# Per-stream addressing in the two-stream walk: repetition counters rebased by stream, setup loop names changed, and the top-two routine given its stream

A Trainium2 kernel in raw Bass, reviewed for correctness before it was run.

## The reference

~~~python
import numpy as np
import jax
import jax.numpy as jnp
def _softmax(x, axis=-1):
    return jax.nn.softmax(x, axis=axis)
def _gelu(x):
    return jax.nn.gelu(x, approximate=True)
def _silu(x):
    return jax.nn.silu(x)
def _sigmoid(x):
    return jax.nn.sigmoid(x)
def _layernorm(x, axis=-1, eps=1e-05):
    m = jnp.mean(x, axis=axis, keepdims=True)
    v = jnp.var(x, axis=axis, keepdims=True)
    return (x - m) / jnp.sqrt(v + eps)
def _scatter_add(tgt, idx, src, axis=0):
    return tgt.at[idx].add(src)
def _segment_sum(src, seg, n):
    return jax.ops.segment_sum(src, seg, n)
kernel_name = 'mk_macaron_d2_jaxref_r8_346f69'
def setup_inputs(seed: int=0):
    np.random.seed(seed)
    _w = jnp.asarray
    def _L0_attn_setup():
        import jax, jax.numpy as jnp
        import numpy as np
        import math
        DK = 128
        key = jax.random.key(seed)
        k1, k2 = jax.random.split(key)
        x = jax.random.normal(k1, (4, 256, 128), dtype=jnp.float32)
        W = jax.random.normal(k2, (128, 3 * DK), dtype=jnp.float32) * (1.0 / math.sqrt(128))
        b = jnp.zeros((3 * DK,), dtype=jnp.float32)
        return {'x': x, 'W': W, 'b': b}
    _L0_attn_in = _L0_attn_setup()
    def _L0_ffn_setup():
        import jax, jax.numpy as jnp
        import numpy as np
        D_MODEL = 128
        N_EXPERTS = 8
        TOP_K = 2
        key = jax.random.key(seed)
        ks = jax.random.split(key, 8)
        d, e = (D_MODEL, N_EXPERTS)
        s = 1.0 / np.sqrt(d)
        return {'x': jax.random.normal(ks[0], (4, 256, d), dtype=jnp.float32), 'W_gate': jax.random.uniform(ks[1], (d, e), jnp.float32, -s, s), 'b_gate': jax.random.uniform(ks[2], (e,), jnp.float32, -s, s), 'W1': jax.random.uniform(ks[3], (e, d, d), jnp.float32, -s, s), 'b1': jax.random.uniform(ks[4], (e, d), jnp.float32, -s, s), 'W2': jax.random.uniform(ks[5], (e, d, d), jnp.float32, -s, s), 'b2': jax.random.uniform(ks[6], (e, d), jnp.float32, -s, s)}
    _L0_ffn_in = _L0_ffn_setup()
    def _L1_attn_setup():
        import jax, jax.numpy as jnp
        import numpy as np
        B, S, D = (4, 512, 128)
        key = jax.random.key(seed)
        kx, kq, kk, kv, kp = jax.random.split(key, 5)
        scale = 1.0 / np.sqrt(D)
        return {'x': jax.random.normal(kx, (B, S, D), dtype=jnp.float32), 'Wq': jax.random.normal(kq, (D, D), dtype=jnp.float32) * scale, 'Wk': jax.random.normal(kk, (D, D), dtype=jnp.float32) * scale, 'Wv': jax.random.normal(kv, (D, D), dtype=jnp.float32) * scale, 'P': jax.random.normal(kp, (D, D), dtype=jnp.float32) * scale}
    _L1_attn_in = _L1_attn_setup()
    def _L1_ffn_setup():
        import jax, jax.numpy as jnp
        import numpy as np
        DIM = 128
        N_HEADS = 16
        N_KV_HEADS = 4
        HEAD_DIM = DIM // N_HEADS
        N_REP = N_HEADS // N_KV_HEADS
        N_EXPERTS = 4
        TOP_K = 2
        HIDDEN = 3 * DIM
        EPS = 1.1920928955078125e-07
        def _rmsnorm(x, g):
            var = jnp.mean(jnp.square(x), axis=-1, keepdims=True)
            return x * jax.lax.rsqrt(var + EPS) * g
        def _rotate_half(x):
            x1, x2 = jnp.split(x, 2, axis=-1)
            return jnp.concatenate([-x2, x1], axis=-1)
        def _rope_tables(S):
            inv_freq = 1.0 / 10000.0 ** (jnp.arange(0, HEAD_DIM, 2, dtype=jnp.float32) / HEAD_DIM)
            freqs = jnp.arange(S, dtype=jnp.float32)[:, None] * inv_freq[None, :]
            emb = jnp.concatenate([freqs, freqs], axis=-1)
            return (jnp.cos(emb), jnp.sin(emb))
        def _attention(x, wq, wk, wv, wo):
            B, S, D = x.shape
            q = (x @ wq).reshape(B, S, N_HEADS, HEAD_DIM).transpose(0, 2, 1, 3)
            k = (x @ wk).reshape(B, S, N_KV_HEADS, HEAD_DIM).transpose(0, 2, 1, 3)
            v = (x @ wv).reshape(B, S, N_KV_HEADS, HEAD_DIM).transpose(0, 2, 1, 3)
            cos, sin = _rope_tables(S)
            q = q * cos + _rotate_half(q) * sin
            k = k * cos + _rotate_half(k) * sin
            k = jnp.repeat(k, N_REP, axis=1)
            v = jnp.repeat(v, N_REP, axis=1)
            scores = jnp.einsum('bhqd,bhkd->bhqk', q, k) / jnp.sqrt(jnp.float32(HEAD_DIM))
            causal = jnp.tril(jnp.ones((S, S), dtype=bool))
            scores = jnp.where(causal, scores, -jnp.inf)
            attn = jax.nn.softmax(scores, axis=-1)
            out = jnp.einsum('bhqk,bhkd->bhqd', attn, v)
            return out.transpose(0, 2, 1, 3).reshape(B, S, D) @ wo
        def _moe(x, gate, w1, w2, w3):
            B, S, D = x.shape
            xf = x.reshape(-1, D)
            probs = jax.nn.softmax(xf @ gate, axis=-1)
            w, idx = jax.lax.top_k(probs, TOP_K)
            w = w / jnp.sum(w, axis=-1, keepdims=True)
            oh = jax.nn.one_hot(idx, N_EXPERTS, dtype=xf.dtype)
            comb = jnp.einsum('nk,nke->ne', w, oh)
            out = jnp.zeros_like(xf)
            for e in range(N_EXPERTS):
                h = jax.nn.silu(xf @ w1[e]) * (xf @ w3[e])
                out = out + comb[:, e:e + 1] * (h @ w2[e])
            return out.reshape(B, S, D)
        key = jax.random.key(seed)
        ks = jax.random.split(key, 12)
        s = 0.02
        B, S = (2, 256)
        return {'x': jax.random.normal(ks[0], (B, S, DIM), jnp.float32), 'g1': jnp.ones((DIM,), jnp.float32), 'g2': jnp.ones((DIM,), jnp.float32), 'wq': jax.random.normal(ks[1], (DIM, N_HEADS * HEAD_DIM), jnp.float32) * s, 'wk': jax.random.normal(ks[2], (DIM, N_KV_HEADS * HEAD_DIM), jnp.float32) * s, 'wv': jax.random.normal(ks[3], (DIM, N_KV_HEADS * HEAD_DIM), jnp.float32) * s, 'wo': jax.random.normal(ks[4], (N_HEADS * HEAD_DIM, DIM), jnp.float32) * s, 'gate': jax.random.normal(ks[5], (DIM, N_EXPERTS), jnp.float32) * s, 'w1': jax.random.normal(ks[6], (N_EXPERTS, DIM, HIDDEN), jnp.float32) * s, 'w2': jax.random.normal(ks[7], (N_EXPERTS, HIDDEN, DIM), jnp.float32) * s, 'w3': jax.random.normal(ks[8], (N_EXPERTS, DIM, HIDDEN), jnp.float32) * s}
    _L1_ffn_in = _L1_ffn_setup()
    _d = {'L0_attn_x': _L0_attn_in['x'], 'L0_attn_W': _L0_attn_in['W'], 'L0_attn_b': _L0_attn_in['b'], 'L0_ffn_W_gate': _L0_ffn_in['W_gate'], 'L0_ffn_b_gate': _L0_ffn_in['b_gate'], 'L0_ffn_W1': _L0_ffn_in['W1'], 'L0_ffn_b1': _L0_ffn_in['b1'], 'L0_ffn_W2': _L0_ffn_in['W2'], 'L0_ffn_b2': _L0_ffn_in['b2'], 'L1_attn_Wq': _L1_attn_in['Wq'], 'L1_attn_Wk': _L1_attn_in['Wk'], 'L1_attn_Wv': _L1_attn_in['Wv'], 'L1_attn_P': _L1_attn_in['P'], 'L1_ffn_g1': _L1_ffn_in['g1'], 'L1_ffn_g2': _L1_ffn_in['g2'], 'L1_ffn_wq': _L1_ffn_in['wq'], 'L1_ffn_wk': _L1_ffn_in['wk'], 'L1_ffn_wv': _L1_ffn_in['wv'], 'L1_ffn_wo': _L1_ffn_in['wo'], 'L1_ffn_gate': _L1_ffn_in['gate'], 'L1_ffn_w1': _L1_ffn_in['w1'], 'L1_ffn_w2': _L1_ffn_in['w2'], 'L1_ffn_w3': _L1_ffn_in['w3']}
    _x0 = _d['L0_attn_x']
    _d['L0_attn_x'] = jax.random.normal(jax.random.fold_in(jax.random.key(seed), 1), (16, 512, 128), dtype=_x0.dtype)
    del _x0
    return _d
def reference(L0_attn_x, L0_attn_W, L0_attn_b, L0_ffn_W_gate, L0_ffn_b_gate, L0_ffn_W1, L0_ffn_b1, L0_ffn_W2, L0_ffn_b2, L1_attn_Wq, L1_attn_Wk, L1_attn_Wv, L1_attn_P, L1_ffn_g1, L1_ffn_g2, L1_ffn_wq, L1_ffn_wk, L1_ffn_wv, L1_ffn_wo, L1_ffn_gate, L1_ffn_w1, L1_ffn_w2, L1_ffn_w3):
    def _L0_attn_ref(x, W, b):
        import jax, jax.numpy as jnp
        import numpy as np
        import math
        DK = 128
        qkv = jnp.einsum('btc,cd->btd', x, W) + b
        q, k, v = jnp.split(qkv, 3, axis=-1)
        scale = 1.0 / math.sqrt(DK)
        weights = jnp.einsum('btc,bTc->btT', q, k) * scale
        T = weights.shape[-1]
        mask = jnp.tril(jnp.ones((T, T), dtype=jnp.float32))
        logits = jnp.where(mask == 0, jnp.float32(-9000000000000000.0), weights)
        attention = jax.nn.softmax(logits, axis=-1)
        values = jnp.einsum('btT,bTc->btc', attention, v)
        return values
    def _L0_ffn_ref(x, W_gate, b_gate, W1, b1, W2, b2):
        import jax, jax.numpy as jnp
        import numpy as np
        D_MODEL = 128
        N_EXPERTS = 8
        TOP_K = 2
        B, T, d = x.shape
        xf = x.reshape(-1, d)
        scores = xf @ W_gate + b_gate
        topk_val, topk_idx = jax.lax.top_k(scores, TOP_K)
        onehot = jax.nn.one_hot(topk_idx, N_EXPERTS, dtype=xf.dtype)
        w = jnp.einsum('nk,nke->ne', topk_val, onehot)
        h = jax.nn.relu(jnp.einsum('nd,edh->neh', xf, W1) + b1)
        y = jnp.einsum('neh,ehd->ned', h, W2) + b2
        out = jnp.einsum('ned,ne->nd', y, w)
        return out.reshape(B, T, d)
    def _L1_attn_ref(x, Wq, Wk, Wv, P):
        import jax, jax.numpy as jnp
        import numpy as np
        B, S, D = (4, 512, 128)
        Q = jnp.einsum('bsd,dk->bsk', x, Wq)
        K = jnp.einsum('bsd,dk->bsk', x, Wk)
        V = jnp.einsum('bsd,dv->bsv', x, Wv)
        scores = jnp.einsum('bsk,btk->bst', Q, K)
        context = jnp.einsum('bst,btv->bsv', scores, V)
        return x + jnp.einsum('bsv,vo->bso', context, P)
    def _L1_ffn_ref(x, g1, g2, wq, wk, wv, wo, gate, w1, w2, w3):
        import jax, jax.numpy as jnp
        import numpy as np
        DIM = 128
        N_HEADS = 16
        N_KV_HEADS = 4
        HEAD_DIM = DIM // N_HEADS
        N_REP = N_HEADS // N_KV_HEADS
        N_EXPERTS = 4
        TOP_K = 2
        HIDDEN = 3 * DIM
        EPS = 1.1920928955078125e-07
        def _rmsnorm(x, g):
            var = jnp.mean(jnp.square(x), axis=-1, keepdims=True)
            return x * jax.lax.rsqrt(var + EPS) * g
        def _rotate_half(x):
            x1, x2 = jnp.split(x, 2, axis=-1)
            return jnp.concatenate([-x2, x1], axis=-1)
        def _rope_tables(S):
            inv_freq = 1.0 / 10000.0 ** (jnp.arange(0, HEAD_DIM, 2, dtype=jnp.float32) / HEAD_DIM)
            freqs = jnp.arange(S, dtype=jnp.float32)[:, None] * inv_freq[None, :]
            emb = jnp.concatenate([freqs, freqs], axis=-1)
            return (jnp.cos(emb), jnp.sin(emb))
        def _attention(x, wq, wk, wv, wo):
            B, S, D = x.shape
            q = (x @ wq).reshape(B, S, N_HEADS, HEAD_DIM).transpose(0, 2, 1, 3)
            k = (x @ wk).reshape(B, S, N_KV_HEADS, HEAD_DIM).transpose(0, 2, 1, 3)
            v = (x @ wv).reshape(B, S, N_KV_HEADS, HEAD_DIM).transpose(0, 2, 1, 3)
            cos, sin = _rope_tables(S)
            q = q * cos + _rotate_half(q) * sin
            k = k * cos + _rotate_half(k) * sin
            k = jnp.repeat(k, N_REP, axis=1)
            v = jnp.repeat(v, N_REP, axis=1)
            scores = jnp.einsum('bhqd,bhkd->bhqk', q, k) / jnp.sqrt(jnp.float32(HEAD_DIM))
            causal = jnp.tril(jnp.ones((S, S), dtype=bool))
            scores = jnp.where(causal, scores, -jnp.inf)
            attn = jax.nn.softmax(scores, axis=-1)
            out = jnp.einsum('bhqk,bhkd->bhqd', attn, v)
            return out.transpose(0, 2, 1, 3).reshape(B, S, D) @ wo
        def _moe(x, gate, w1, w2, w3):
            B, S, D = x.shape
            xf = x.reshape(-1, D)
            probs = jax.nn.softmax(xf @ gate, axis=-1)
            w, idx = jax.lax.top_k(probs, TOP_K)
            w = w / jnp.sum(w, axis=-1, keepdims=True)
            oh = jax.nn.one_hot(idx, N_EXPERTS, dtype=xf.dtype)
            comb = jnp.einsum('nk,nke->ne', w, oh)
            out = jnp.zeros_like(xf)
            for e in range(N_EXPERTS):
                h = jax.nn.silu(xf @ w1[e]) * (xf @ w3[e])
                out = out + comb[:, e:e + 1] * (h @ w2[e])
            return out.reshape(B, S, D)
        x = x + _attention(_rmsnorm(x, g1), wq, wk, wv, wo)
        x = x + _moe(_rmsnorm(x, g2), gate, w1, w2, w3)
        return x
    x = L0_attn_x
    x = x + 0.5 * _L0_ffn_ref(_layernorm(x, axis=-1), L0_ffn_W_gate, L0_ffn_b_gate, L0_ffn_W1, L0_ffn_b1, L0_ffn_W2, L0_ffn_b2)
    x = x + _L0_attn_ref(_layernorm(x, axis=-1), L0_attn_W, L0_attn_b)
    x = x + 0.5 * _L0_ffn_ref(_layernorm(x, axis=-1), L0_ffn_W_gate, L0_ffn_b_gate, L0_ffn_W1, L0_ffn_b1, L0_ffn_W2, L0_ffn_b2)
    x = x + 0.5 * _L1_ffn_ref(_layernorm(x, axis=-1), L1_ffn_g1, L1_ffn_g2, L1_ffn_wq, L1_ffn_wk, L1_ffn_wv, L1_ffn_wo, L1_ffn_gate, L1_ffn_w1, L1_ffn_w2, L1_ffn_w3)
    x = x + _L1_attn_ref(_layernorm(x, axis=-1), L1_attn_Wq, L1_attn_Wk, L1_attn_Wv, L1_attn_P)
    x = x + 0.5 * _L1_ffn_ref(_layernorm(x, axis=-1), L1_ffn_g1, L1_ffn_g2, L1_ffn_wq, L1_ffn_wk, L1_ffn_wv, L1_ffn_wo, L1_ffn_gate, L1_ffn_w1, L1_ffn_w2, L1_ffn_w3)
    return x
_drawn_inputs = setup_inputs
def setup_inputs(seed=0):
    import zlib
    import numpy as np
    out = dict(_drawn_inputs(seed))
    spreads = {'L0_attn_b': (0.0, 0.1), 'L1_ffn_g1': (1.0, 0.6), 'L1_ffn_g2': (1.0, 0.6)}
    factors = {'L1_ffn_wq': 8.0,
     'L1_ffn_wk': 8.0,
     'L1_ffn_wv': 8.0,
     'L1_ffn_wo': 8.0,
     'L1_ffn_gate': 8.0,
     'L1_ffn_w1': 8.0,
     'L1_ffn_w2': 8.0,
     'L1_ffn_w3': 8.0}
    for name, (base, spread) in spreads.items():
        noise = np.random.default_rng([zlib.crc32(name.encode()), seed]).standard_normal(out[name].shape)
        drawn = base * np.exp(spread * noise) if base else spread * noise
        out[name] = jnp.asarray(drawn.astype(out[name].dtype))
    for name, factor in factors.items():
        out[name] = (out[name] * factor).astype(out[name].dtype)
    return out
~~~

## The kernel before

This version read memory that it had not written, or went out of bounds:

~~~text
RuntimeError: Attempt to read data for sbuf tensor hot_0 (id: 70) accessed memory that's uninitialized
~~~

Parts that the change does not touch are left out, as marked.

~~~python
from contextlib import ExitStack
import concourse.bass as bass
from concourse import mybir
F32 = mybir.dt.float32
BF16 = mybir.dt.bfloat16
ALU = mybir.AluOpType
ACT = mybir.ActivationFunctionType
AX_X = mybir.AxisListType.X
DVE_OWN, POOL_OWN = 176, 88
P = 128
LN_EPS = 1e-5
RMS_EPS = 1.1920928955078125e-07
MASKED = -1.0e30
TAKEN = -3.0e38
class Nth:
    def __init__(self, turn, step, first):
        self.turn, self.step, self.first = turn, step, first
    def times(self, n, plus=0):
        fixed = self.first * n + plus
        if isinstance(self.turn, int):
            return self.turn * self.step * n + fixed
        return self.turn * (self.step * n) + fixed
    def is_zeroth(self):
        return isinstance(self.turn, int) and self.turn * self.step + self.first == 0
class Rises:
    def __init__(self, sem, each):
        self.sem, self.each = sem, each
    def at(self, nth, n):
        return nth.times(self.each, n)
class Own:
# ... lines 31 to 45 left out
def macaron_kernel(nc, ins, out):
    x_dram = ins["x"]
    B, S, D = x_dram.shape
    T = S // P
    NE0 = ins["W1"].shape[0]
    NE1, _, HID = ins["w1"].shape
    CH = HID // P
    NU = NE1 * CH
    H, KV = 16, 4
    REP = H // KV
    HD = D // H
    HK = HD * KV
    PART = 3
    ROWS = PART * PART * HD
    QK = ROWS + PART
    TURNS = B // 2
    assert D == P and T == 4 and HD == 8 and REP == 4 and CH == 3 and B % 2 == 0 and TURNS >= 3
    NSTACK = 2 * PART * PART
    MXU, TU, PAIRS = 11, 10, 5
    RING = 6
    RING0, RING_BANKS, AV = (0, 4), 3, (3, 7)
    S0, S1, Y0, Y1 = (0, 4), (1, 5), (2, 6), (3, 7)
    FRONT_W = [3, 3, 2]
    FFN_W = FRONT_W + [1.5] * NE0 + [2, 2, 1]
    ATTN0_W = FRONT_W + [3] + [2.0] * (T + 2)
    MOE_W = [4, 3] + FRONT_W + [2] + [1.6] * (NU + 2)
    LINEAR_W = FRONT_W + [2] * 4
    FRONT, FFN, ATTN0, MOE, LINEAR = len(FRONT_W), len(FFN_W), len(ATTN0_W), len(MOE_W), len(LINEAR_W)
    PRE_W = FRONT_W + [8, 9, 9]
    def mx_tick(g, u): return MXU * g + u
    def nmax_tick(g): return MXU * g + MXU + 1
    def t_tick(g, u): return MXU * g + MXU + 5 + u
    def av_tick(g, v): return t_tick(g, 2 * v + 1) + 2
    def oturn_tick(g): return av_tick(g, PAIRS - 1) + 1
    HEADS = oturn_tick(KV - 1) + 2
    HEADS_W = [0.9] * HEADS
    MX_AT = {mx_tick(g, u): (g, u) for g in range(KV) for u in range(MXU)}
    NMAX_AT = {nmax_tick(g): g for g in range(KV)}
    T_AT = {t_tick(g, u): (g, u) for g in range(KV) for u in range(TU)}
    AV_AT = {av_tick(g, v): (g, v) for g in range(KV) for v in range(PAIRS)}
    OTURN_AT = {oturn_tick(g): g for g in range(KV)}
    NORM_AT = {oturn_tick(g) + 1: g for g in range(KV)}
    RING_USES = []
# ... lines 89 to 95 left out
    T_UNITS = []
# ... lines 97 to 99 left out
    def pieces(unit):
# ... lines 101 to 103 left out
        if kind == "third":
            return [(0, a, 2, 2), (2 * P, a + 1, 2, 2)]
        return [(0, a, 3, 3), (P, a, 1, 1)]
    MX_UNITS = [(3, [j]) for j in range(REP)] + [(2, [j]) for j in range(REP)] + [(1, [0, 1]), (1, [2, 3]),
                                                                                (0, [0, 1, 2, 3])]
    assert len(MX_UNITS) == MXU
    with ExitStack() as ctx:
        def sb(name, shape, dt=F32):
            return ctx.enter_context(nc.sbuf_tensor(name, shape, dt))
        def pair(name, shape, dt=F32):
            return [sb(f"{name}_{s}", shape, dt) for s in range(2)]
        def rises(name, each=1):
            return [Rises(ctx.enter_context(nc.semaphore(f"{name}_{s}")), each) for s in range(2)]
        def once(name):
            return Rises(ctx.enter_context(nc.semaphore(name)), 1)
        bank = ctx.enter_context(nc.psum_tensor("bank", [P, 8, 512], F32))
# ... lines 120 to 141 left out
        AT = sb("AT", [P, P])
        C = sb("C", [P, P])
        gain = sb("gain", [P, 2])
        mproj = sb("mproj", [P, 2 * P + 3 * HK])
        wo = sb("wo", [P, P])
        gate = sb("gate", [P, NE1])
        w13 = sb("w13", [P, 2, NE1, HID])
        w2 = sb("w2", [P, NE1, CH, P])
        w_q, w_qs = mproj[:, 0:P], mproj[:, P:2 * P]
        w_kk = mproj[:, 2 * P:2 * P + 2 * HK]
        w_v = mproj[:, 2 * P + 2 * HK:]
        Xin = pair("Xin", [P, T, P])
        X = pair("X", [P, T, P])
        XN = pair("XN", [P, T, P])
        Y = pair("Y", [P, T, P])
        XR = pair("XR", [P, T, P])
# ... lines 158 to 169 left out
        hot = pair("hot", [P, 3, T, NE0])
        escore = pair("escore", [P, T, NE1])
        epick = pair("epick", [P, T, NE1])
        esum = pair("esum", [P, 2, T])
        wroute = pair("wroute", [P, T, NE0])
        wrouteT = pair("wrouteT", [NE0, S])
        GR = 3
        work = pair("work", [P, 9, S])
        def area(first, count, rows=P):
            return [w[0:rows, first:first + count, :] for w in work]
        def single(first, rows=P):
            return [w[0:rows, first, :] for w in work]
        hT = area(0, 2)
        tanhT, h1T, upT, gT = area(0, 2), area(2, 2), area(4, 2), area(6, GR)
# ... lines 184 to 187 left out
        E, OT = area(0, RING), area(RING, 2)
# ... lines 189 to 196 left out
        k_part = pair("k_part", [HK, PART, S], BF16)
        Qs = pair("Qs", [QK, H, S], BF16)
        Ks = pair("Ks", [QK, KV, S], BF16)
        Vp = pair("Vp", [P, T, KV, 32])
        nmax = pair("nmax", [P, 2, REP, T])
        nrest = pair("nrest", [P, REP, T])
        nparts = pair("nparts", [P, 2, T, PART, REP], BF16)
        nmaxT = pair("nmaxT", [PART * REP, 2, S], BF16)
        den = pair("den", [P, T, REP])
        heads_out = pair("heads_out", [P, T, H, HD])
        aT = pair("aT", [P, S])
        loaded = once("loaded")
# ... lines 209 to 211 left out
        fold_ready = once("fold_ready")
        x_loaded = rises("x_loaded", 16)
        x_free = rises("x_free", 16)
        stats_ready = rises("stats_ready")
        rstd_ready = rises("rstd_ready")
# ... lines 217 to 238 left out
        down_done = rises("down_done", NU)
        down_used = rises("down_used", NE1 * T)
        qkv_ready = rises("qkv_ready", 3)
        qk_saved = rises("qk_saved", 2)
# ... lines 243 to 276 left out
        dve_own = Own(ctx.enter_context(nc.semaphore("dve_own")), DVE_OWN)
        pool_own = Own(ctx.enter_context(nc.semaphore("pool_own")), POOL_OWN)
        x_v = x_dram.rearrange("b (t p) d -> b p t d", p=P)
        out_v = out.rearrange("b (t p) d -> b p t d", p=P)
        loads = [
# ... lines 282 to 293 left out
            (w2[:, :, :, :], ins["w2"].rearrange("e (c p) d -> p e c d", p=P)),
        ]
        def idle(ticks):
            for _ in range(ticks):
                yield
        def weave(*streams):
            queues = [[(w, program) for times, program in stream for w in times] for stream in streams]
            taken = [0.0 for _ in queues]
            while any(queues):
                k = min((k for k, q in enumerate(queues) if q), key=lambda k: taken[k] + queues[k][0][0])
                w, program = queues[k].pop(0)
                next(program)
                taken[k] += w
            for stream in streams:
                for _, program in stream:
                    assert next(program, "end") == "end"
        def walk(ffn, attn0, linear, moe, pre, heads, eng, own=None):
            def layer0(t, c, s):
                def f(k):
                    return Nth(t, 8, 8 * c + k)
                return [(FFN_W, ffn(Nth(t, 2, 2 * c), f(0), s, Nth(t, 1, c))),
                        (ATTN0_W, attn0(Nth(t, 1, c), f(1), s)),
                        (FFN_W, ffn(Nth(t, 2, 2 * c + 1), f(2), s, None)),
                        (PRE_W, pre(Nth(t, 2, 2 * c), f(3), s))]
            def rest(t, s, last):
                one, two = Nth(t, 2, 0), Nth(t, 2, 1)
                return [(HEADS_W, heads(one, s)),
                        (MOE_W, moe(one, Nth(t, 8, 4), s, None, None if last else Nth(t, 1, 1))),
                        (LINEAR_W, linear(Nth(t, 1, 0), Nth(t, 8, 5), s)),
                        (PRE_W, pre(two, Nth(t, 8, 6), s)), (HEADS_W, heads(two, s)),
                        (MOE_W, moe(two, Nth(t, 8, 7), s, Nth(t, 1, 0), None))]
            def turn(t, last):
                weave(layer0(t, 0, 0) + rest(t, 0, last), rest(t, 1, last) + ([] if last else layer0(t, 1, 1)))
            weave(layer0(0, 0, 1))
            turn(0, False)
            with eng.Fori(1, TURNS - 1) as t:
                if own:
                    own.enter(t, 1)
                turn(t, False)
            if own:
                own.leave(TURNS - 2)
            turn(TURNS - 1, True)
        block = ctx.enter_context(nc.Block())
        @block.sync
        def _(sp):
            for s in (1, 0):
                sp.dma_start(Xin[s][:, :, :], x_v[s]).then_inc(x_loaded[s].sem, 16)
            for dst, src in loads:
                sp.dma_start(dst, src).then_inc(loaded.sem, 16)
            def ffn(n, f, s, batch):
                yield from idle(FFN)
            def attn0(n, f, s):
                yield from idle(ATTN0)
            def linear(n, f, s):
                yield from idle(LINEAR)
            def moe(n, f, s, batch, load):
                if load is not None:
                    sp.wait_ge(y_used[s].sem, y_used[s].at(n, T))
                    sp.dma_start(Xin[s][:, :, :], x_v[load.times(2, s)]).then_inc(x_loaded[s].sem, 16)
                yield from idle(MOE - 1)
                if batch is not None:
                    sp.wait_ge(down_used[s].sem, down_used[s].at(n, NE1 * T))
                    sp.dma_start(out_v[batch.times(2, s)], X[s][:, :, :]).then_inc(x_free[s].sem, 16)
                yield
            def pre(n, f, s):
                yield from idle(FRONT + 1)
                for a, ready in enumerate((part0_ready, part1_ready, part2_ready)):
                    sp.wait_ge(ready[s].sem, ready[s].at(n, 1))
                    for c in range(PART):
                        r = (c * PART + a) * HD
                        sp.dma_start(Ks[s][r:r + HD, :, :], k_part[s][:, a, :]).then_inc(stacked[s].sem, 16)
                    sp.wait_ge(ready[s].sem, ready[s].at(n, 2))
                    for c in range(PART):
                        r = (a * PART + c) * HD
                        sp.dma_start(Qs[s][r:r + HD, :, :], q_part[s][:, a, :]).then_inc(stacked[s].sem, 16)
                    if a != 1:
                        yield
            def heads(n, s):
                for k in range(HEADS):
                    if k in NMAX_AT:
                        g = NMAX_AT[k]
                        sp.wait_ge(nmaxT_ready[s].sem, nmaxT_ready[s].at(n, g + 1))
                        sp.dma_start(Qs[s][ROWS:QK, g * REP:(g + 1) * REP, :],
                                     nmaxT[s][:, g % 2, :]).then_inc(nmax_stacked[s].sem, 16)
                    yield
            walk(ffn, attn0, linear, moe, pre, heads, sp)
            for s in range(2):
                sp.wait_ge(x_free[s].sem, 16 * TURNS)
        @block.tensor
        def _(pe):
            mm = nc.tensor.matmul
            def tr4(dst_bank, src, signal):
                for t in range(T):
                    i = nc.tensor.transpose(bank[:, dst_bank, t * P:(t + 1) * P], src[:, t, :], ident[:, :])
                i.then_inc(signal.sem, 1)
            pe.wait_ge(loaded.sem, 16 * len(loads))
            pe.wait_ge(const_ready.sem, 1)
            mm(bank[:, 0, 0:P], WkT[:, :], WqT[:, :], start=True, stop=True)
            mm(bank[:, 1, 0:P], WvT[:, :], Wp[:, :], start=True, stop=True).then_inc(fold_pe.sem, 1)
            pe.wait_ge(fold_ready.sem, 2)
            def front(f, s, src):
                yield
                yield
                pe.wait_ge(normed[s].sem, normed[s].at(f, 1))
                tr4(Y0[s], src, turned[s])
                yield
            def ffn(n, f, s, batch):
                yield from front(f, s, XN[s])
                x = xT[s][:, :]
# ... lines 403 to 435 left out
                yield
            def attn0(n, f, s):
                yield from front(f, s, XN[s])
                x = xT[s][:, :]
# ... lines 440 to 447 left out
                for k in range(T + 2):
# ... lines 449 to 474 left out
                    yield
            def linear(n, f, s):
                yield from front(f, s, XN[s])
                for t in range(T):
# ... lines 479 to 493 left out
                yield
            def moe(n, f, s, batch, load):
                pe.wait_ge(heads_ready[s].sem, heads_ready[s].at(n, KV))
                tr4(Y0[s], heads_out[s][:, :, :, :].rearrange("p t h d -> p t (h d)"), a_turned[s])
# ... lines 498 to 507 left out
                for t in range(T):
                    i = mm(bank[:, Y0[s], t * NE1:(t + 1) * NE1], x[:, t * P:(t + 1) * P], gate[:, :],
                           start=True, stop=True)
                i.then_inc(mgate_ready[s].sem, 1)
                yield
                for k in range(NU + 2):
# ... lines 514 to 536 left out
                    yield
            def pre(n, f, s):
                yield from front(f, s, XR[s])
                x = xT[s][:, :]
# ... lines 541 to 549 left out
                yield
            def heads(n, s):
                def mx_unit(g, u):
                    t, heads = MX_UNITS[u]
                    b = take_ring(("mx", (g, u)))
                    w = (t + 1) * P
                    for c, j in enumerate(heads):
                        mm(bank[:, b, c * w:(c + 1) * w], Qs[s][0:ROWS, g * REP + j, t * P:w], Ks[s][0:ROWS, g, 0:w],
                           start=True, stop=True)
                        i = mm(bank[:, b, c * w + t * P:(c + 1) * w], identb[:, :], causalb[:, :],
                               start=False, stop=True, skip_group_check=True)
                    i.then_inc(mx_ready[s].sem, 1)
                def take_ring(use):
                    r = RING_USES.index(use)
                    if r >= RING_BANKS:
# ... lines 565 to 571 left out
                        elif what == "nmax":
                            pe.wait_ge(nmaxT_ready[s].sem, nmaxT_ready[s].at(n, which + 1))
                        else:
                            pe.wait_ge(heads_ready[s].sem, heads_ready[s].at(n, which + 1))
                    return ring_bank(use, s)
                def nmax_turn(g):
                    pe.wait_ge(nparts_ready[s].sem, nparts_ready[s].at(n, g + 1))
# ... lines 579 to 621 left out
        def _(act):
            A = nc.scalar.activation
# ... lines 624 to 626 left out
            def front(f, s):
# ... lines 628 to 631 left out
                yield
            def ffn(n, f, s, batch):
                yield from front(f, s)
                for e in range(NE0):
# ... lines 636 to 645 left out
                yield
            def attn0(n, f, s):
                yield from front(f, s)
                act.wait_ge(qkv_ready[s].sem, qkv_ready[s].at(n, 1))
# ... lines 650 to 662 left out
                yield
            def linear(n, f, s):
                yield from front(f, s)
                for k, (dst, b) in enumerate(((gram, S0), (gramC, S1), (mix, S0))):
# ... lines 667 to 669 left out
                yield
            def moe(n, f, s, batch, load):
                act.wait_ge(a_turned[s].sem, a_turned[s].at(n, 1))
                A(aT[s][:, :], bank[:, Y0[s], :], ACT.Copy).then_inc(aT_ready[s].sem, 1)
# ... lines 674 to 677 left out
                for u in range(NU):
                    if u == 1:
                        act.wait_ge(mshift_ready[s].sem, mshift_ready[s].at(n, 1))
                        A(escore[s][:, :, :], score2[s][:, :, 0:NE1], ACT.Exp).then_inc(mexp_ready[s].sem, 1)
                    act.wait_ge(h1_ready[s].sem, h1_ready[s].at(n, u + 1))
                    if u >= 2:
# ... lines 684 to 690 left out
                yield
            def pre(n, f, s):
                yield from front(f, s)
                act.wait_ge(rope_ready[s].sem, rope_ready[s].at(n, 1))
# ... lines 695 to 703 left out
                yield
            def heads(n, s):
                for k in range(HEADS):
                    if k in NMAX_AT:
# ... lines 708 to 713 left out
                    if k in T_AT:
# ... lines 715 to 719 left out
                        A(E[s][:, m % RING, :], bank[:, ring_bank(("t", (g, u)), s), :], ACT.Exp,
                          scale=float(HD) ** -0.5).then_inc(e_ready[s].sem, 1)
                    if k in AV_AT and AV_AT[k][1] == PAIRS - 1:
                        g = AV_AT[k][0]
# ... lines 724 to 727 left out
                    yield
            walk(ffn, attn0, linear, moe, pre, heads, act)
        @block.gpsimd
        def _(pool):
            G = nc.gpsimd
            def own(i):
                pool_own.rise(pool, i)
                pool.nop(nofuse=True)
            def wait(signal, nth, n):
                pool.wait_ge(signal.sem, signal.at(nth, n))
                pool.nop(nofuse=True)
            wait(const_ready, Nth(0, 0, 0), 1)
            def front(f, s, layer, root):
                ve, rs, mean, var = var_eps[s][:, :], rstd[s][:, :], mv[s][:, :, 0], mv[s][:, :, 1]
                wait(stats_ready[s], f, 1)
                if layer:
                    own(G.tensor_scalar(ve, var, LN_EPS, None, ALU.add))
                    last = G.tensor_tensor(rs, ve, minus_half[:, :], ALU.pow)
                if root:
                    if layer:
                        own(last)
                        own(G.tensor_tensor(rsq[s][:, :], rs, rs, ALU.mult))
                        own(G.tensor_tensor(rms_in[s][:, :], rsq[s][:, :], var, ALU.mult))
                    else:
                        own(G.tensor_tensor(rsq[s][:, :], mean, mean, ALU.mult))
                        own(G.tensor_tensor(rms_in[s][:, :], rsq[s][:, :], var, ALU.add))
                    own(G.tensor_scalar(ve, rms_in[s][:, :], RMS_EPS, None, ALU.add))
                    last = G.tensor_tensor(rms[s][:, :], ve, minus_half[:, :], ALU.pow)
                last.then_inc(rstd_ready[s].sem, 1)
                yield
                yield
                yield
            def ffn(n, f, s, batch):
                yield from front(f, s, True, False)
                yield from idle(FFN - FRONT)
            def attn0(n, f, s):
                yield from front(f, s, True, False)
                yield from idle(ATTN0 - FRONT)
            def linear(n, f, s):
                yield from front(f, s, True, False)
                yield from idle(LINEAR - FRONT)
            def moe(n, f, s, batch, load):
                yield
                yield
# ... lines 772 to 782 left out
                yield
            def pre(n, f, s):
                yield from front(f, s, True, True)
                yield from idle(3)
            def heads(n, s):
                def parts(g):
                    p = nparts[s][:, g % 2]
# ... lines 790 to 798 left out
                def mask(g, u):
# ... lines 800 to 804 left out
                    elif kind == "third":
                        v, pat = slot.rearrange("p (a q) -> p a q", a=2)[:, :, 0:P], [[0, 2], [1, P]]
                    else:
                        v, pat = slot[:, 0:2 * P].rearrange("p (a q) -> p a q", a=2), [[0, 2], [1, P]]
                    G.affine_select(out=v, in_=v, compare_op=ALU.is_ge, fill=0.0, base=0, pattern=pat,
                                    channel_multiplier=-1).then_inc(e_masked[s].sem, 1)
                for k in range(HEADS):
                    if k in T_AT:
                        mask(*T_AT[k])
                    if k in MX_AT and MX_AT[k][1] == MXU - 1:
                        parts(MX_AT[k][0])
                    yield
            walk(ffn, attn0, linear, moe, pre, heads, pool, pool_own)
        @block.vector
        def _(dve):
            V_ = nc.vector
            def own(i):
                dve_own.rise(dve, i)
            def tiles(v):
                return v.rearrange("p (t d) -> p t d", t=T)
            V_.memset(minus_half[:, :], -0.5)
            for s in range(2):
                V_.memset(Vp[s][:, :, :, :], 0.0)
                i = V_.memset(Ks[s][64:QK, :, :], 1.0)
            i.then_inc(cleared.sem, 1)
            dve.wait_ge(cleared.sem, 1)
            for s in range(2):
                V_.memset(Vp[s][:, :, :, HD:HD + 1], 1.0)
            dve.wait_ge(loaded.sem, 16 * len(loads))
            V_.tensor_copy(identb[:, :], ident[:, :])
            V_.tensor_copy(causalb[:, :], causal[:, :])
            V_.tensor_scalar(mproj[:, :], mproj[:, :], gain[:, 0:1], None, ALU.mult)
            V_.tensor_scalar(gate[:, :], gate[:, :], gain[:, 1:2], None, ALU.mult)
            V_.tensor_scalar(w13[:, :, :, :], w13[:, :, :, :], gain[:, 1:2], None, ALU.mult)\
                .then_inc(const_ready.sem, 1)
            def front(f, s, src, layer, root):
                for t in range(T):
                    i = V_.bn_stats(stats[s][:, t, :], src[:, t, :])
                own(i)
                dve.nop(nofuse=True)
                for t in range(T):
                    i = V_.bn_aggr(mv[s][:, t, :], stats[s][:, t, :])
                i.then_inc(stats_ready[s].sem, 1)
                yield
                dve.wait_ge(rstd_ready[s].sem, rstd_ready[s].at(f, 1))
                if layer:
                    for t in range(T):
                        i = V_.tensor_scalar(XN[s][:, t, :], src[:, t, :], mv[s][:, t, 0:1],
                                             rstd[s][:, t:t + 1], ALU.subtract, ALU.mult)
                    src = XN[s]
                if root:
                    if layer:
                        own(i)
                    for t in range(T):
                        i = V_.tensor_scalar(XR[s][:, t, :], src[:, t, :], rms[s][:, t:t + 1], None, ALU.mult)
                i.then_inc(normed[s].sem, 1)
                yield
                yield
            def wide(v, n):
                return v.unsqueeze(2).to_broadcast([P, T, n])
            def top_two(n):
                sc = score[s][:, :, 0:n]
                rk = rank[:, :, NE0 - n:]
                for k in range(2):
                    src = sc if k == 0 else score2[s][:, :, 0:n]
                    tb, hb = tie[s][:, k, :, 0:n], hot[s][:, k, :, 0:n]
                    own(V_.tensor_reduce(top[s][:, 2 * k, :], src, AX_X, ALU.max))
                    own(V_.tensor_tensor(tb, src, wide(top[s][:, 2 * k, :], n), ALU.is_equal))
                    own(V_.tensor_tensor(tb, tb, rk, ALU.mult))
                    own(V_.tensor_reduce(top[s][:, 2 * k + 1, :], tb, AX_X, ALU.max))
                    own(V_.tensor_tensor(hb, tb, wide(top[s][:, 2 * k + 1, :], n), ALU.is_equal))
                    if k == 0:
                        own(V_.scalar_tensor_tensor(out=score2[s][:, :, 0:n], in0=hb, scalar=TAKEN, in1=sc,
                                                    op0=ALU.mult, op1=ALU.add))
                own(V_.tensor_tensor(hot[s][:, 2, :, 0:n], hot[s][:, 0, :, 0:n], hot[s][:, 1, :, 0:n], ALU.add))
            def ffn(n, f, s, batch):
                src = X[s]
                if batch is not None:
                    src = Xin[s]
                    dve.wait_ge(x_loaded[s].sem, batch.times(16, 16))
                yield from front(f, s, src, True, False)
                dve.wait_ge(gate_ready[s].sem, gate_ready[s].at(n, 1))
                V_.tensor_tensor(score[s][:, :, :], bank[:, Y0[s], 0:T * NE0].rearrange("p (t e) -> p t e", t=T),
                                 bg[:, :].unsqueeze(1).to_broadcast([P, T, NE0]), ALU.add)\
                    .then_inc(gate_read[s].sem, 1)
                dve.wait_ge(gate_read[s].sem, gate_read[s].at(n, 1))
                top_two(NE0)
                V_.scalar_tensor_tensor(out=wroute[s][:, :, :], in0=hot[s][:, 2, :, :], scalar=0.5,
                                        in1=score[s][:, :, :], op0=ALU.mult, op1=ALU.mult)\
                    .then_inc(route_ready[s].sem, 1)
                dve.wait_ge(route_ready[s].sem, route_ready[s].at(n, 1))
                if batch is not None and not batch.is_zeroth():
                    dve.wait_ge(x_free[s].sem, batch.times(16))
                yield
                for e in range(NE0):
                    dve.wait_ge(y_ready[s].sem, y_ready[s].at(n, e + 1))
                    base = src if e == 0 else X[s][:, :, :]
                    for t in range(T):
                        if e:
                            dve.wait_ge(y_used[s].sem, y_used[s].at(n, (e - 1) * T + t + 1))
                        V_.scalar_tensor_tensor(out=X[s][:, t, :],
                                                in0=bank[:, (Y1, Y0)[e % 2][s], t * P:(t + 1) * P],
                                                scalar=wroute[s][:, t, e:e + 1], in1=base[:, t, :],
                                                op0=ALU.mult, op1=ALU.add).then_inc(y_used[s].sem, 1)
                    yield
# ... lines 910 to 915 left out
                yield
            def attn0(n, f, s):
                yield from front(f, s, X[s], True, False)
                dve.wait_ge(qkv_ready[s].sem, qkv_ready[s].at(n, 3))
# ... lines 920 to 922 left out
                for k in range(T + 1):
                    if k < T:
                        t, w = k, (k + 1) * P
                        dve.wait_ge(s_ready[s].sem, s_ready[s].at(n, t + 1))
                        own(V_.tensor_reduce(neg_max[s][:, t:t + 1], bank[:, (S0, Y1)[t % 2][s], 0:w], AX_X, ALU.max, negate=True))
                        V_.tensor_scalar(neg_bias[s][:, t:t + 1], neg_max[s][:, t:t + 1], float(D) ** -0.5, None,
                                         ALU.mult).then_inc(bias_ready[s].sem, 1)
                    if k >= 1:
# ... lines 931 to 943 left out
                yield
            def linear(n, f, s):
                yield from front(f, s, X[s], True, False)
                yield
# ... lines 948 to 954 left out
            def moe(n, f, s, batch, load):
# ... lines 956 to 962 left out
                dve.wait_ge(mgate_ready[s].sem, mgate_ready[s].at(n, 1))
                sc = score[s][:, :, 0:NE1]
                V_.tensor_copy(sc, bank[:, Y0[s], 0:T * NE1].rearrange("p (t e) -> p t e", t=T))\
                    .then_inc(mgate_read[s].sem, 1)
                dve.wait_ge(mgate_read[s].sem, mgate_read[s].at(n, 1))
                yield
                for k in range(NU + 2):
                    if k == 2:
                        dve.wait_ge(mexp_ready[s].sem, mexp_ready[s].at(n, 1))
                        own(V_.tensor_tensor(epick[s][:, :, :], escore[s][:, :, :], hot[s][:, 2, :, 0:NE1], ALU.mult))
                        own(V_.tensor_reduce(esum[s][:, 0, :], epick[s][:, :, :], AX_X, ALU.add))
                        own(V_.reciprocal(esum[s][:, 1, :], esum[s][:, 0, :]))
                        own(V_.scalar_tensor_tensor(out=wroute[s][:, :, 0:NE1], in0=epick[s][:, :, :], scalar=0.25,
                                                    in1=wide(esum[s][:, 1, :], NE1), op0=ALU.mult, op1=ALU.mult))
                    if k < NU:
                        dve.wait_ge(h3_ready[s].sem, h3_ready[s].at(n, k + 1))
                        dve.wait_ge(tanh_ready[s].sem, tanh_ready[s].at(n, k + 1))
                        if k >= 2:
                            dve.wait_ge(g_ready[s].sem, g_ready[s].at(n, k - 1))
                        V_.scalar_tensor_tensor(out=upT[s][:, k % 2, :], in0=tanhT[s][:, k % 2, :], scalar=1.0,
                                                in1=bank[:, S1[s], :], op0=ALU.add, op1=ALU.mult)\
                            .then_inc(up_ready[s].sem, 1)
                    if k == 0:
                        top_two(NE1)
                        V_.tensor_tensor(score2[s][:, :, 0:NE1], sc, wide(top[s][:, 0, :], NE1), ALU.subtract)\
                            .then_inc(mshift_ready[s].sem, 1)
                    if k >= 2 and (k - 2) % CH == CH - 1:
                        e = (k - 2) // CH
                        dve.wait_ge(down_done[s].sem, down_done[s].at(n, k - 1))
                        for t in range(T):
                            if e:
                                dve.wait_ge(down_used[s].sem, down_used[s].at(n, (e - 1) * T + t + 1))
                            i = V_.scalar_tensor_tensor(out=X[s][:, t, :],
                                                        in0=bank[:, (Y1, Y0)[e % 2][s], t * P:(t + 1) * P],
                                                        scalar=wroute[s][:, t, e:e + 1], in1=X[s][:, t, :],
                                                        op0=ALU.mult, op1=ALU.add)
                            i.then_inc(down_used[s].sem, 1)
                    if k == NU + 1:
                        dve.wait_ge(down_used[s].sem, down_used[s].at(n, NE1 * T))
                    yield
            def pre(n, f, s):
                yield from front(f, s, X[s], True, True)
                dve.wait_ge(proj_ready[s].sem, proj_ready[s].at(n, 1))
# ... lines 1006 to 1025 left out
                dve.wait_ge(proj_ready[s].sem, proj_ready[s].at(n, 4))
                V_.tensor_copy(Vp[s][:, :, :, 0:HD],
                               bank[:, Y1[s], 0:T * HK].rearrange("p (t v d) -> p t v d", t=T, v=KV))\
                    .then_inc(v_ready[s].sem, 1)
                yield
            def heads(n, s):
                def mx_unit(g, u):
                    t, heads = MX_UNITS[u]
                    dve.wait_ge(mx_ready[s].sem, mx_ready[s].at(n, g * MXU + u + 1))
                    if u == 0 and g >= 2:
                        dve.wait_ge(nparts_ready[s].sem, nparts_ready[s].at(n, g - 1))
                    c, w = len(heads), (t + 1) * P
                    src = bank[:, ring_bank(("mx", (g, u)), s), 0:c * w].rearrange("p (j k) -> p j k", j=c)
                    V_.tensor_reduce(nmax[s][:, g % 2, heads[0]:heads[0] + c, t], src, AX_X, ALU.max,
                                     negate=True).then_inc(mx_used[s].sem, 1)
                def normalize(g):
                    dve.wait_ge(o_turned[s].sem, o_turned[s].at(n, g + 1))
                    o = bank[:, ring_bank(("oturn", g), s), :].rearrange("p (t j r) -> p t j r", t=T, j=REP)
                    own(V_.reciprocal(den[s][:, :, :], o[:, :, :, HD]))
                    for t in range(T):
                        i = V_.tensor_tensor(heads_out[s][:, t, g * REP:(g + 1) * REP, :], o[:, t, :, 0:HD],
                                             den[s][:, t, :].unsqueeze(2).to_broadcast([P, REP, HD]), ALU.mult)
                    i.then_inc(heads_ready[s].sem, 1)
                for k in range(HEADS):
# ... lines 1050 to 1053 left out
                    yield
            walk(ffn, attn0, linear, moe, pre, heads, dve, dve_own)
def _rope_tables(np, S, dims, heads):
    inv = (1.0 / 10000.0 ** (np.arange(0, dims, 2, dtype=np.float32) / np.float32(dims))).astype(np.float32)
    freqs = np.arange(S, dtype=np.float32)[:, None] * inv[None, :]
    emb = np.concatenate([freqs, freqs], axis=-1).T
    sign = np.where(np.arange(dims) < dims // 2, -1.0, 1.0).astype(np.float32)[:, None]
    return (np.repeat(np.cos(emb).astype(np.float32), heads, axis=0),
            np.repeat(np.sin(emb).astype(np.float32) * sign, heads, axis=0))
def kernel(**inputs):
    import numpy as np
    import concourse.bacc as bacc
    from concourse.bass_utils import run_bass_kernel_spmd
    H, KV, HD = 16, 4, 8
    x = inputs["L0_attn_x"]
    B, S, D = x.shape
    def by_dim(w, heads):
        return w.reshape(D, heads, HD).transpose(0, 2, 1).reshape(D, heads * HD)
    def swapped(w):
        return w.reshape(D, 2, -1)[:, ::-1, :].reshape(D, -1)
    W, b = inputs["L0_attn_W"], inputs["L0_attn_b"]
    wq, wk = by_dim(inputs["L1_ffn_wq"], H), by_dim(inputs["L1_ffn_wk"], KV)
    cosq, sinq = _rope_tables(np, S, HD, H)
    cosk, sink = _rope_tables(np, S, HD, KV)
    arrays = {
        "x": x, "W_gate": inputs["L0_ffn_W_gate"], "b_gate": inputs["L0_ffn_b_gate"],
# ... lines 1080 to 1093 left out
    for name, a in arrays.items():
        a = np.ascontiguousarray(a)
        feed[f"in_{name}"] = a
        ins[name] = nc.dram_tensor(f"in_{name}", a.shape, mybir.dt.from_np(a.dtype), kind="ExternalInput").ap()
    out = nc.dram_tensor("out_x", (B, S, D), F32, kind="ExternalOutput").ap()
    macaron_kernel(nc, ins, out)
    r = run_bass_kernel_spmd(nc, [feed], core_ids=[0])
    return r.results[0]["out_x"]
~~~

## The change

The kernel keeps two batch streams in flight, with stream 1 half a pass ahead of stream 0, and every engine emits the same weave of both. The change makes each helper on the vector engine act on the stream it is called for, and renames the setup loop variables so that no helper can pick one up by accident. It also writes the repetition numbers of layer 0 and of the rest of the pass from the base `t + s`, which reflects that stream 1 runs ahead.

~~~diff
--- before.py
+++ after.py
@@ -308,21 +308,22 @@
                 for _, program in stream:
                     assert next(program, "end") == "end"
         def walk(ffn, attn0, linear, moe, pre, heads, eng, own=None):
             def layer0(t, c, s):
-                def f(k):
-                    return Nth(t, 8, 8 * c + k)
-                return [(FFN_W, ffn(Nth(t, 2, 2 * c), f(0), s, Nth(t, 1, c))),
-                        (ATTN0_W, attn0(Nth(t, 1, c), f(1), s)),
-                        (FFN_W, ffn(Nth(t, 2, 2 * c + 1), f(2), s, None)),
-                        (PRE_W, pre(Nth(t, 2, 2 * c), f(3), s))]
+                def nth(step, k):
+                    return Nth(t + s, step, step * (c - s) + k)
+                return [(FFN_W, ffn(nth(2, 0), nth(8, 0), s, nth(1, 0))),
+                        (ATTN0_W, attn0(nth(1, 0), nth(8, 1), s)),
+                        (FFN_W, ffn(nth(2, 1), nth(8, 2), s, None)),
+                        (PRE_W, pre(nth(2, 0), nth(8, 3), s))]
             def rest(t, s, last):
-                one, two = Nth(t, 2, 0), Nth(t, 2, 1)
-                return [(HEADS_W, heads(one, s)),
-                        (MOE_W, moe(one, Nth(t, 8, 4), s, None, None if last else Nth(t, 1, 1))),
-                        (LINEAR_W, linear(Nth(t, 1, 0), Nth(t, 8, 5), s)),
-                        (PRE_W, pre(two, Nth(t, 8, 6), s)), (HEADS_W, heads(two, s)),
-                        (MOE_W, moe(two, Nth(t, 8, 7), s, Nth(t, 1, 0), None))]
+                def nth(step, k):
+                    return Nth(t + s, step, k - step * s)
+                return [(HEADS_W, heads(nth(2, 0), s)),
+                        (MOE_W, moe(nth(2, 0), nth(8, 4), s, None, None if last else nth(1, 1))),
+                        (LINEAR_W, linear(nth(1, 0), nth(8, 5), s)),
+                        (PRE_W, pre(nth(2, 1), nth(8, 6), s)), (HEADS_W, heads(nth(2, 1), s)),
+                        (MOE_W, moe(nth(2, 1), nth(8, 7), s, nth(1, 0), None))]
             def turn(t, last):
                 weave(layer0(t, 0, 0) + rest(t, 0, last), rest(t, 1, last) + ([] if last else layer0(t, 1, 1)))
             weave(layer0(0, 0, 1))
             turn(0, False)
@@ -335,10 +336,10 @@
             turn(TURNS - 1, True)
         block = ctx.enter_context(nc.Block())
         @block.sync
         def _(sp):
-            for s in (1, 0):
-                sp.dma_start(Xin[s][:, :, :], x_v[s]).then_inc(x_loaded[s].sem, 16)
+            for stream in (1, 0):
+                sp.dma_start(Xin[stream][:, :, :], x_v[stream]).then_inc(x_loaded[stream].sem, 16)
             for dst, src in loads:
                 sp.dma_start(dst, src).then_inc(loaded.sem, 16)
             def ffn(n, f, s, batch):
                 yield from idle(FFN)
@@ -376,10 +377,10 @@
                         sp.dma_start(Qs[s][ROWS:QK, g * REP:(g + 1) * REP, :],
                                      nmaxT[s][:, g % 2, :]).then_inc(nmax_stacked[s].sem, 16)
                     yield
             walk(ffn, attn0, linear, moe, pre, heads, sp)
-            for s in range(2):
-                sp.wait_ge(x_free[s].sem, 16 * TURNS)
+            for stream in range(2):
+                sp.wait_ge(x_free[stream].sem, 16 * TURNS)
         @block.tensor
         def _(pe):
             mm = nc.tensor.matmul
             def tr4(dst_bank, src, signal):
@@ -822,15 +823,15 @@
                 dve_own.rise(dve, i)
             def tiles(v):
                 return v.rearrange("p (t d) -> p t d", t=T)
             V_.memset(minus_half[:, :], -0.5)
-            for s in range(2):
-                V_.memset(Vp[s][:, :, :, :], 0.0)
-                i = V_.memset(Ks[s][64:QK, :, :], 1.0)
+            for stream in range(2):
+                V_.memset(Vp[stream][:, :, :, :], 0.0)
+                i = V_.memset(Ks[stream][64:QK, :, :], 1.0)
             i.then_inc(cleared.sem, 1)
             dve.wait_ge(cleared.sem, 1)
-            for s in range(2):
-                V_.memset(Vp[s][:, :, :, HD:HD + 1], 1.0)
+            for stream in range(2):
+                V_.memset(Vp[stream][:, :, :, HD:HD + 1], 1.0)
             dve.wait_ge(loaded.sem, 16 * len(loads))
             V_.tensor_copy(identb[:, :], ident[:, :])
             V_.tensor_copy(causalb[:, :], causal[:, :])
             V_.tensor_scalar(mproj[:, :], mproj[:, :], gain[:, 0:1], None, ALU.mult)
@@ -861,9 +862,9 @@
                 yield
                 yield
             def wide(v, n):
                 return v.unsqueeze(2).to_broadcast([P, T, n])
-            def top_two(n):
+            def top_two(n, s):
                 sc = score[s][:, :, 0:n]
                 rk = rank[:, :, NE0 - n:]
                 for k in range(2):
                     src = sc if k == 0 else score2[s][:, :, 0:n]
@@ -887,9 +888,9 @@
                 V_.tensor_tensor(score[s][:, :, :], bank[:, Y0[s], 0:T * NE0].rearrange("p (t e) -> p t e", t=T),
                                  bg[:, :].unsqueeze(1).to_broadcast([P, T, NE0]), ALU.add)\
                     .then_inc(gate_read[s].sem, 1)
                 dve.wait_ge(gate_read[s].sem, gate_read[s].at(n, 1))
-                top_two(NE0)
+                top_two(NE0, s)
                 V_.scalar_tensor_tensor(out=wroute[s][:, :, :], in0=hot[s][:, 2, :, :], scalar=0.5,
                                         in1=score[s][:, :, :], op0=ALU.mult, op1=ALU.mult)\
                     .then_inc(route_ready[s].sem, 1)
                 dve.wait_ge(route_ready[s].sem, route_ready[s].at(n, 1))
@@ -982,9 +983,9 @@
                         V_.scalar_tensor_tensor(out=upT[s][:, k % 2, :], in0=tanhT[s][:, k % 2, :], scalar=1.0,
                                                 in1=bank[:, S1[s], :], op0=ALU.add, op1=ALU.mult)\
                             .then_inc(up_ready[s].sem, 1)
                     if k == 0:
-                        top_two(NE1)
+                        top_two(NE1, s)
                         V_.tensor_tensor(score2[s][:, :, 0:NE1], sc, wide(top[s][:, 0, :], NE1), ALU.subtract)\
                             .then_inc(mshift_ready[s].sem, 1)
                     if k >= 2 and (k - 2) % CH == CH - 1:
                         e = (k - 2) // CH
~~~

## The check

The check is the build for the chip, then a run in the instruction-level simulator with its race detector on. The run must end, and the outputs must be finite and agree with the reference within bounds. The ways it can end:

A. it passes
B. a data race: two accesses to the same memory (SBUF, PSUM or DRAM) that nothing orders, a PSUM bank conflict among them
C. a semaphore race: a wait that different increments can meet, or an increment or clear that is not ordered with a wait and can change what the wait sees
D. deadlock or hang: instructions wait on each other for ever, whether the build finds the cycle, the simulator stops, or the run times out
E. NaN or inf turns up in an output or on the way
F. wrong values: finite, but they differ from the reference by more than the check allows
G. a read of memory that was never written or still holds another tile's data, or an access out of bounds
H. the build refuses the kernel: no space, an operand or instruction that the hardware rules do not allow, or a check of the builder such as low-precision accumulation
I. the chip stops the program with an error

## The review, before the run

**The earlier failure.** `top_two(n)` had no `s` of its own. It read the `s` left over from `for s in range(2)` in the vector block, which is 1. Stream 1's opening pass therefore worked. Stream 0's first `ffn` filled `hot[1]` and then read `hot[s][:, 2, :, :]` with s = 0, which is the reported read of `hot_0`. Both callers now pass `s`. Inside `top_two`, `score`, `score2`, `tie`, `top` and `hot` all take it, and `rank` is shared and read-only.

**Other leaked names.** `front`, `ffn`, `attn0`, `linear`, `moe`, `pre` and `heads` take `s` as a parameter. `mx_unit`, `normalize`, `mask`, `parts` and `take_ring` are nested in `heads`. `wide`, `tiles`, `own` and `tr4` use no stream. A missed name would now raise a NameError at build; no visible line has one.

**Repetition numbers.**
- Layer 0 gives (t+s)·step + step·(c−s) + k = step·(t+c) + k, as before.
- The rest gives (t+s)·step + k − step·s = step·t + k, as before.
- The opening pass of stream 1 has `Nth(1, 1, -1)`, so `is_zeroth()` is still true and no `x_free` wait is emitted.
- In turn 0, `layer0(0, 1, 1)` gives batch 1, which waits for `x_free` at 16.
- With B = 16 and TURNS = 8, the loop runs t = 1 to 6. Stream 1's load index is 2(t+1)+1, at most 15. Its store index is 2(t+1)−1, from 3 to 13. Both stay inside DRAM.

**Least trusted place.** `self.turn * (self.step * n) + fixed` now sees a loop value plus 1 and a negative `fixed`. For example, `y_used` in stream 1's first `moe` waits for (t+1)·64 − 60, which is 64t + 4. The final value is always positive, and t starts at 1. What remains is how the builder lowers the sum and how many registers it takes.

**Own counters.** `top_two` still makes 12 rises per call, so the totals per turn that `DVE_OWN` and `POOL_OWN` describe do not move.

**Xin and X.** Sync reloads `Xin[s]` after `y_used` reaches 2t·32 + 4, when all four tiles of expert 0 have consumed the old batch. The vector engine waits for `x_loaded` at 16·batch + 16. It writes X for a new batch only after `x_free` reaches 16·batch. The store waits for `down_used` at `NE1 * T`.

**Router in moe.** `top_two(NE1, s)` runs at k = 0, and its last write is covered by `own`. ACT's Exp waits for `mshift_ready` at u = 1. The vector engine waits for `mexp_ready` at k = 2 before it reads `escore` and `hot`. No wait looks to a later tick of its own stream, so the weave closes no cycle here. `rank[:, :, NE0 - n:]` has n columns for both n = 8 and n = 4, and `TAKEN` stays finite in fp32.

**PSUM.** Stream 0 has banks 0 to 3 and stream 1 has banks 4 to 7. Interleaving the streams therefore makes no bank conflict between them. In `mx_unit` each causal add directly follows its own `start=True` product, so a later start in that bank loses no open sum. This fits the PSUM page of the Trainium skill, where a first matmul clears the written-bits of the bank and leaves the data.

**Buffers used again.** `work` is per stream. `tanhT` and `upT` overlay `E`, and the engines that write them first wait for `h1_ready` or `h3_ready` from PE, after PE's reads of `E`. `nmax[g % 2]` is guarded by `nparts_ready` at g − 1.

**Initial contents.** `Vp` is cleared and then given its ones column behind `cleared`. `Ks` rows 72 to 74 come from the memset, and rows 0 to 71 from the DMAs.

**Numerics.** The 0.25 in `wroute` is 0.5 from the tanh form of silu times the 0.5 residual factor. The 0.5 in `ffn` matches the reference.

**What stays open.** The earlier run stopped in stream 0's first `ffn`. `moe`, `linear`, the later part of `heads` and the runtime loop were not reached, and parts of them are left out here.

A 0.64, B 0.08, C 0.05, D 0.06, E 0.01, F 0.06, G 0.04, H 0.05, I 0.01

Forecast: A.

## The result

The version passed the check.

## Why

**The stream that `top_two` works on.** In the earlier kernel `top_two(n)` took `s` from the enclosing vector block. There `for s in range(2)` had left it at 1, so no call ever wrote `hot_0`. The first reader of `hot_0` in the vector queue is stream 0's first `ffn`, at `in0=hot[s][:, 2, :, :]`. The tool named `hot_0`, which fits.

Now both callers pass the stream, as `top_two(NE0, s)` and `top_two(NE1, s)`, and every per-stream buffer inside is indexed by that argument. Had only one call been left without `s`, Python would have stopped with a missing argument. Had the loops been renamed without the new parameter, the name `s` would most likely have been undefined.

**Order inside `top_two`.** Every instruction of it goes through `own(...)`. One call makes five rises per pass of `k`, one more for `score2`, and one for the final add, which is 12. The new argument changes no count, so the totals behind `DVE_OWN` stay as they were. One rise added or dropped would have to be matched in that constant; the body of `Own` is left out.

**Repetition numbers.** `layer0` gives (t+s)·step + step·(c−s) + k, which is step·(t+c) + k. `rest` gives (t+s)·step + k − step·s, which is step·t + k. Both equal the old numbers.

A slip was close by. With `step * c` in place of `step * (c - s)`, stream 1's opening batch would be 1 instead of 0. The vector engine would wait for `x_loaded` at 32, while the load at the start gives 16. In sync's code the next load stands later, in `moe`, and waits for `y_used`. The vector engine raises `y_used` only after its own `x_loaded` wait, so neither would move. That variant was not run.

**First and last batch.** `Nth(1, 1, -1)` makes `is_zeroth()` true, so the opening pass emits no `x_free` wait. In the loop stream 1 loads index 2(t+1)+1, at most 15 for t = 6, and B is 16. Each stream stores once per turn, so eight turns meet `sp.wait_ge(x_free[stream].sem, 16 * TURNS)` at 128.

**Reuse of `X` and `Xin`.** `y_used[s].at(n, T)` holds the reload until expert 0 has consumed all four tiles of the old batch. The store waits for `down_used` at `NE1 * T`. The next batch writes `X` only after `dve.wait_ge(x_free[s].sem, batch.times(16))`.

**PSUM.** The visible bank tuples keep stream 0 on banks 0 to 3 and stream 1 on 4 to 7. The two setup products use banks 0 and 1, and `pe.wait_ge(fold_ready.sem, 2)` stands before any later product.

**What the evidence does not settle.** The earlier run and this one differ in several edits at once. The `top_two` change explains the old failure by itself. The rewritten counters are equal in value, and neither half was run without the other. The ring waits, the body of `Own` and many semaphore declarations are left out, so their soundness rests on the pass. The pass shows the given shapes only.

## On a chip

The Trainium skill's DMA page says that an intermediate count does not tell which bytes have landed. `stacked[s]` is raised by many transfers and its waits are left out above. No run on a chip is shown.

## The review in hindsight

The forecast was right. Two steps decided it: tracing the leaked `s` in `top_two(n)` to the read of `hot_0`, and expanding both forms of `nth` until they equalled the old numbers. The second step turned the largest-looking part of the diff into no change of value. The doubt about `self.turn * (self.step * n) + fixed` with a negative `fixed` was fairly left open, and the build accepted it.

Two small flaws remain. "Stream 1's opening pass therefore worked" says more than the earlier run shows, since that run shows only that the pass did not stop the simulator before the bad read. The PSUM paragraph gave banks 0 to 3 to stream 0 and did not mention the setup products in banks 0 and 1, which `pe.wait_ge(fold_ready.sem, 2)` orders.

## What to carry to other kernels

When helpers are defined inside a function that also has loops, check every free name in them against loop variables that outlive their loop. A leaked index can be right for one stream and wrong for the other, as the read of `hot_0` showed. When counters are rewritten, expand old and new forms for each caller, the opening pass and the last trip included, and compare the wait values as numbers.
